# Transformer layer: cross-attention, relative self-attention and ternary feed-forward

A Trainium2 kernel in raw Bass, and a series of changes to it. Each change is traced through the code, then its result is given.

The kernel first prepares folded cross-attention weights and runs cross-attention over batch pairs. It then runs a `dense` pass over 128-row tiles, in which each call works on tile `t` (projections), tile `t - 1` (self-attention) and tile `t - 2` (feed-forward). Each engine has its own `dense` function in raw program order, and explicit semaphores with counts that grow by tile are all that orders the engines. PSUM is shared by name: `ws`, `wr` and `ww` hold projections and transposes, `scores_ps` holds attention scores, relative terms and context, and `u_ps` holds turned weights and the feed-forward output. The feed-forward weights are made ternary in eight pieces during the first two calls and turned in sixteen `turn_w` groups placed between the other tensor work.

## The inputs

The reference program's inputs, by name, type and shape:

~~~text
x: float32 [16, 64, 512]
ctx_768: float32 [16, 1601, 384]
L0_xattn_ln1_g: float32 [512]
L0_xattn_ln1_b: float32 [512]
L0_xattn_ln2_g: float32 [384]
L0_xattn_ln2_b: float32 [384]
L0_xattn_Wq: float32 [512, 512]
L0_xattn_bq: float32 [512]
L0_xattn_Wk: float32 [384, 512]
L0_xattn_bk: float32 [512]
L0_xattn_Wv: float32 [384, 512]
L0_xattn_bv: float32 [512]
L0_xattn_Wo: float32 [512, 512]
L0_xattn_bo: float32 [512]
L0_attn_Wq: float32 [512, 512]
L0_attn_bq: float32 [512]
L0_attn_Wk: float32 [512, 512]
L0_attn_bk: float32 [512]
L0_attn_Wv: float32 [512, 512]
L0_attn_bv: float32 [512]
L0_attn_Wo: float32 [512, 512]
L0_attn_bo: float32 [512]
L0_attn_rel_emb: float32 [1023, 32]
L0_ffn_W1: float32 [2048, 512]
L0_ffn_b1: float32 [2048]
L0_ffn_W2: float32 [512, 2048]
L0_ffn_b2: float32 [512]
~~~

## The kernel

This version passes the check below. Parts that the changes do not touch are left out, as marked.

~~~python
from contextlib import ExitStack
import concourse.bass as bass
from concourse import mybir
F32 = mybir.dt.float32
F16 = mybir.dt.float16
BF16 = mybir.dt.bfloat16
ALU = mybir.AluOpType
ACT = mybir.ActivationFunctionType
AX = mybir.AxisListType
P = 128
def build_program(nc, A, out, dump=None):
    B, L, D = A["x"].shape
    _, S, DC = A["ctx_768"].shape
    E = A["L0_xattn_Wq"].shape[1]
    ROWS = B * L
    NT = ROWS // P
    KD, KC, KE = D // P, DC // P, E // P
    FT = S // P
    TAIL = S - FT * P
    NJ = FT + 1
    GROUPS = [range(0, 4), range(4, 9), range(9, NJ)]
    NG = len(GROUPS)
    GROUP_OF = {j: g for g, js in enumerate(GROUPS) for j in js}
    BANKT = 512 // L
    SCALE = float(E) ** -0.5
    EPS = 1e-5
    ctx = ExitStack()
    with ctx:
        def sb(name, shape, dt=F32, stack=ctx):
            return stack.enter_context(nc.sbuf_tensor(name, shape, dt))
        def sem(name):
            return ctx.enter_context(nc.semaphore(name))
        bank = [ctx.enter_context(nc.psum_tensor(f"bank{i}", [P, 512], F32)) for i in range(2)]
        scores_ps = [ctx.enter_context(nc.psum_tensor(f"scores_ps{i}", [P, 1024], F32)) for i in range(2)]
        u_ps = ctx.enter_context(nc.psum_tensor("u_ps", [P, 512], F32))
        max_ps = ctx.enter_context(nc.psum_tensor("max_ps", [P, 512], F32))
        ones_f = sb("ones_f", [P, P])
        ident_f = sb("ident_f", [P, P])
        ident_h = sb("ident_h", [P, P], F16)
        ones_h = sb("ones_h", [P, P], F16)
        minus_half = sb("minus_half", [P, 16])
        x_sb = sb("x_sb", [P, NT, D])
        VEC = {}
# ... lines 44 to 49 left out
        NVEC = rows
        vec = sb("vec", [P, NVEC])
        vec_s = sb("vec_s", [P, NVEC])
        def cols(key, c):
            return vec_s[:, VEC[key][0] + c:VEC[key][0] + c + 1]
        def col(key, c):
            return vec[:, VEC[key][0] + c:VEC[key][0] + c + 1]
# ... lines 57 to 63 left out
        AREA = 173 * 1024 + 288
        area = sb("area", [P, AREA // 4])
        def carve(at, shape, dt=F32):
            size = 1
            for n in shape[1:]:
                size *= n
            size *= mybir.dt.size(dt)
            assert at % 4 == 0 and at + size <= AREA, (at, size)
            v = area[0:shape[0], at // 4:(at + size + 3) // 4]
            v = v if dt == F32 else v.bitcast(dt)
            if len(shape) > 2:
                letters = "abcde"[:len(shape) - 1]
                v = v.rearrange(f"p ({' '.join(letters)}) -> p {' '.join(letters)}", **{l: n for l, n in zip(letters[1:], shape[2:])})
            return v, at + (size + 3) // 4 * 4
# ... lines 78 to 86 left out
        DENSE_KEPT = at
# ... lines 88 to 96 left out
        F = A["L0_ffn_b1"].shape[0]
        KF = F // P
        H = D // A["L0_attn_rel_emb"].shape[1]
        DH = D // H
        HC = P // DH
        HP = H // 2
        REL = 2 * L
        MAXP = (A["L0_attn_rel_emb"].shape[0] + 1) // 2
# ... lines 105 to 111 left out
        DENSE_BIG = at
        WPIECE = 4 * F // 4
# ... lines 114 to 119 left out
        NPART = 3
# ... lines 121 to 163 left out
        psb, at = carve(at, [P, H, L])
        ptT, at = carve(at, [P, HP, P])
        ctxT, at = carve(at, [P, KD, P])
        zn, at = carve(at, [P, D])
        zh, at = carve(at, [P, KD, P], F16)
        zl, at = carve(at, [P, KD, P], F16)
        wneg, _ = carve(at, [P, WPIECE], F16)
        wter = [carve(at + (i + 1) * WPIECE * 2, [P, WPIECE], F16)[0] for i in range(3)]
        gf, at = carve(at, [P, KF, P])
        gh, at = carve(at, [P, KF, P], F16)
        gl, at = carve(at, [P, KF, P], F16)
        xb2, at = carve(at, [P, D])
        ot, at = carve(at, [P, D])
        xc, at = carve(at, [P, D])
# ... lines 178 to 181 left out
        wraw += early_wraw
        def sm(a, n=1):
            return small[:, a:a + n]
        STAT1, MV1, VE1, RS1, STAT2, MV2, VE2, RS2 = 0, 6, 8, 9, 10, 16, 18, 19
        WSUM, WSCALE, WTHR, WNTHR, BMAX, FS, FINV, BEXP = 20, 28, 30, 32, 39, 40, 41, 42
        ksc = sm(48, KD)
        skew = nc.dram_tensor("skew", (P, H * REL), F32, kind="Internal").ap()
        ws, wr, ww = bank[0], bank[1], max_ps
        gbank = [scores_ps[1][:, 0:512], scores_ps[1][:, 512:1024]]
        names = """consts_ready ident_ready vec_loaded vec_T vec_ready wq_loaded wk_loaded
            ln_stat ln_aggr ln_var ln_rstd ln_done xT_ready yT_out prep_ps prep_out uc_ready a_fp32 a_part
            xvo_loaded wo_ps wo_out sel_ready raw_tail_zero bn_done aggr_done var_ready negmu_ready rstd_ready nb_ready xn_done hi_ready lo_ready
            tp_ready evac_done score_done max_a max_b max_tail max_all maxT_ready maxq_ready maxbc_ready maxbc_copied
            sub_done exp_done ph_ready pl_ready pv_done rz_ready c_ready out_stored
            dense_loaded rows_loaded abv_loaded zeros_done rel_ps rel_step ab_step wsum_done wthr_ready neg_done ter_done turned_w_ps turned_w
# ... lines 197 to 204 left out
        x_loaded = [sem(f"x_loaded{h}") for h in range(2)]
        wsum_loaded = [sem(f"wsum_loaded{i}") for i in range(4)]
        wraw_loaded = [sem(f"wraw_loaded{i}") for i in range(4)]
        acur_loaded = [sem(f"acur_loaded{u}") for u in range(2)]
        ctx_in = A["ctx_768"]
        NAF = NPART * (KC + 1)
        tb = [scores_ps[0][:, 0:512], scores_ps[0][:, 512:1024], scores_ps[1][:, 0:512], scores_ps[1][:, 512:1024]]
        xb3 = [bank[0], bank[1], max_ps]
        OUT_WKT = KE
        OUT_WQT = OUT_WKT + KE
        OUT_S = OUT_WQT + KE
        OUT_T = OUT_S + KE
        OUT_QK = OUT_T + KD
        OUT_UC = OUT_QK + 1
        OUT_C = OUT_UC + 1
        XVO_TURNED, XVO_ROW = KE, KE + KC + 1
        WO_OUT = KE
        XVO_EARLY = KE + 2
        EXTRA = {0: ("fold", 0, tb[2], ("a_fp32", KC + 1)),
                 2: ("fold", 1, tb[3], ("a_fp32", KC + 1)),
                 4: ("xvo", XVO_EARLY, u_ps, ("wo_out", WO_OUT + XVO_EARLY - 2)),
                 6: ("fold", 2, tb[2], ("a_fp32", NAF + 1)),
                 8: ("xvo", XVO_EARLY + 1, tb[3], ("a_fp32", NAF + 2)),
                 10: ("fold", 3, u_ps, ("wo_out", WO_OUT + XVO_EARLY)),
                 12: ("xvo", XVO_EARLY + 2, tb[2], ("a_fp32", NAF + 3))}
        FBANK = [wr, ww, wr, ww]
        TURN_AT = [{"k": [0], "relative": [1], "values": [2, 3]},
                   {"scores": [4], "xattn_o": [5], "y_turn": [6], "q": [7], "k": [8], "relative": [9], "att_turn": [10, 11],
                    "values": [12], "att_values": [13], "att_o": [14, 15]}]
        W_BUF = [0, 1, 2, 3, 0, 1, 0, 1]
        W_BEFORE = {4: 0, 5: 1, 6: 4, 7: 5}
        NW = 8
        def w_piece(i):
            if i < NW // 2:
                return A["L0_ffn_W1"].rearrange("(c p) e -> p c e", p=P)[:, 4 * i:4 * i + 4, :]
            return A["L0_ffn_W2"].rearrange("(c p) e -> p c e", p=P)[:, i - 4:i - 3, :]
        def before(k, u):
            return (k, 0) if u == 1 else (k - 1, 1)
        def after(k, u):
            return (k, 1) if u == 0 else (k + 1, 0)
        def turned(u, j):
            return bank[(u + j) % 2][:, 0:KC * P].bitcast(F16).rearrange("p (h c k) -> p h c k", h=2, c=KC)
        PV_AT = {j: (2, [j + 5]) for j in range(8)}
        PV_AT |= {9: (1, [0, 1]), 10: (1, [2]), 11: (1, [3]), 12: (1, [4])}
        def back(k, u, d):
            return (k, u) if d == 0 else back(*before(k, u), d - 1)
        def at_least(eng, semaphore, value):
            if not (isinstance(value, int) and value <= 0):
                eng.wait_ge(semaphore, value)
        def wait_alone(eng, semaphore, value):
            eng.wait_ge(s["ident_ready"], 1)
            eng.wait_ge(semaphore, value)
        out_rows = out.rearrange("b l d -> (b l) d")
        def rows(t):
            return slice(t * P, (t + 1) * P) if isinstance(t, int) else bass.ds(t * P, P)
        def tile(t):
            return x_sb[:, t, :] if isinstance(t, int) else x_sb[:, bass.ds(t, 1), :].squeeze(1)
# ... lines 262 to 272 left out
        def _(sp):
# ... lines 274 to 295 left out
            def load_a(n, u):
                sp.dma_start(acur[u][:, :, :], a_all[:, n, :, :] if isinstance(n, int) else
                             a_all[:, bass.ds(n, 1), :, :].squeeze(1)).then_inc(acur_loaded[u], 16)
# ... lines 299 to 321 left out
            for h in range(HC):
                sp.dma_start(rel_rows[:, h, :], A["L0_attn_rel_emb"][first_rel:first_rel + REL, :]).then_inc(s["rows_loaded"], 16)
            for dst, key in ((xbo, "xattn_bo"), (abo, "attn_bo"), (fb2, "ffn_b2")):
                sp.dma_start(dst, A["L0_" + key].partition_broadcast(P)).then_inc(s["rows_loaded"], 16)
            def more_for_sum(g):
                load_for_sum(4 + g)
                if g == NG - 1:
                    load_for_sum(NW - 1)
            load_next(1, 0, more_for_sum)
            load_next(1, 1)
            sp.wait_ge(s["wsum_done"], NW)
            for dst, key in ((awq, "attn_Wq"), (awk, "attn_Wk"), (awv, "attn_Wv"), (awo, "attn_Wo")):
                sp.dma_start(dst, A["L0_" + key].rearrange("(c p) e -> p c e", p=P)).then_inc(s["dense_loaded"], 16)
# ... lines 335 to 338 left out
            def load_w(i):
                if i in W_BEFORE:
                    sp.wait_ge(s["ter_done"], W_BEFORE[i] + 1)
                src = w_piece(i)
                sp.dma_start(wraw[W_BUF[i]].rearrange("p (c e) -> p c e", c=src.shape[1]), src).then_inc(wraw_loaded[W_BUF[i]], 16)
            for i in range(4):
                load_w(i)
            sp.wait_ge(s["xb_ready"], 1)
            sp.dma_start(abv, A["L0_attn_bv"].partition_broadcast(P)).then_inc(s["abv_loaded"], 16)
            for i in range(4, 6):
                load_w(i)
            def skew_store(t):
                at_least(sp, s["radd_done"], t)
                sp.wait_ge(s["g_taken"], KD * (t + 1))
                sp.dma_start(skew, gs.rearrange("p h r -> p (h r)")).then_inc(s["g_stored"], 16)
            def skew_load(t):
                sp.wait_ge(s["g_stored"], 16 * (t + 1))
                for v in range(2):
                    src = bass.AP(tensor=skew.tensor, offset=v * L * H * REL + L - 1, ap=[[H * REL - 1, L], [REL, H], [1, L]])
                    sp.dma_start(rsk[v * L:(v + 1) * L, :, :], src).then_inc(s["r_loaded"], 16)
            def store(t):
                wait_alone(sp, s["out_ready"], t + 1)
                sp.dma_start(out_rows[rows(t), :], ot).then_inc(s["stored"], 16)
            def dense(t, c1, c2, c3):
                if c1:
                    skew_store(t)
# ... lines 365 to 370 left out
            run_dense(sp, dense)
            sp.wait_ge(s["stored"], 16 * NT)
        @block.gpsimd
        def _(pool):
# ... lines 375 to 384 left out
            for i in range(4):
                sl = slice(NT // 2 * (i % 2), NT // 2 * (i % 2 + 1))
                pool.wait_ge(s["ln_var"], i + 1)
                pool.tensor_tensor(ln_r[:, sl], ln_ve[:, sl], minus_half[:, 0:NT // 2], ALU.pow).then_inc(s["ln_rstd"], 1)
            def rstd(k, u, g):
                n = 2 * k + u
# ... lines 391 to 401 left out
            def p_low(k, u):
                n = 2 * k + u
                pool.wait_ge(s["ph_ready"], n + 1)
                pool.tensor_tensor(pl[u][:, :, :], pf[u][:, :, :], ph[u][:, :, :], ALU.subtract).then_inc(s["pl_ready"], 1)
            def step(k, u, first=False, last=False):
                for j in range(NJ):
                    low_part(k, u, j)
# ... lines 409 to 425 left out
            def pw(a, b, t, var, done):
                pool.wait_ge(s[var], t + 1)
                pool.tensor_tensor(sm(b), sm(a), minus_half[:, 0:1], ALU.pow).then_inc(s[done], 1)
            pool.wait_ge(s["c_ready"], B)
            pool.affine_select(out=anti_f[:, :], in_=ones_f[:, :], compare_op=ALU.is_equal, fill=0.0, base=-(P - 1),
                               pattern=[[1, P]], channel_multiplier=1).then_inc(s["rel_step"], 1)
            pool.wait_ge(s["rel_step"], 1)
            pool.wait_ge(s["rows_loaded"], 16 * (HC + 3))
            pool.tensor_tensor(xbo, xbo, xvo_bias, ALU.add).then_inc(s["xb_ready"], 1)
            pool.wait_ge(s["xb_ready"], 1)
            def with_bias(ts):
                for t in ts:
                    pool.tensor_tensor(x_sb[:, t, :], x_sb[:, t, :], xbo, ALU.add).then_inc(s["xb_ready"], 1)
            with_bias([0])
            pool.memset(kbd, 0.0).then_inc(s["zeros_done"], 1)
            pool.memset(vbd, 0.0).then_inc(s["zeros_done"], 1)
            def dense(t, c1, c2, c3):
                if c1:
                    pw(VE1, RS1, t, "va1", "rs1")
                if isinstance(t, int) and t == 0:
                    with_bias(range(1, NT))
                if c2:
                    pw(VE2, RS2, t - 1, "va2", "rs2")
                    pool.wait_ge(s["ao_taken"], t)
                    at_least(pool, s["out_ready"], t - 1)
                    pool.tensor_tensor(xb2, zc, fb2, ALU.add).then_inc(s["xb2_ready"], 1)
            run_dense(pool, dense)
        @block.scalar
        def _(act):
            act.wait_ge(s["ident_ready"], 1)
            act.copy(ident_h[:, :], ident_f[:, :]).then_inc(s["ident_ready"], 1)
            act.copy(ones_h[:, :], ones_f[:, :]).then_inc(s["ident_ready"], 1)
            act.wait_ge(s["vec_ready"], 2)
            for e in range(KE):
                act.wait_ge(s["prep_ps"], e + 1)
                act.copy(wkT[:, e, 0:DC], tb[e][:, 0:DC]).then_inc(s["prep_out"], 1)
            for e in range(KE):
                act.wait_ge(s["prep_ps"], KE + e + 1)
                act.copy(wqT[:, e, :], tb[e]).then_inc(s["prep_out"], 1)
            act.wait_ge(s["prep_ps"], 2 * KE + 2)
            for e in range(KE):
                act.activation(wkT[:, e, DC:DC + 1], u_ps[:, e:e + 1], ACT.Identity, bias=col("xattn_bk", e), scale=1.0).then_inc(s["prep_out"], 1)
            act.wait_ge(s["prep_ps"], 2 * KE + 2)
            for e in range(KE):
                act.activation(t_vec[:, e:e + 1], u_ps[:, KE + e:KE + e + 1], ACT.Identity, bias=col("xattn_bq", e), scale=1.0).then_inc(s["prep_out"], 1)
            for c in range(KD):
                act.wait_ge(s["prep_ps"], 2 * KE + 3 + c)
                act.activation(wqk[:, c, :], tb[c][:, 0:DC + 1], ACT.Identity, bias=0.0, scale=col("xattn_ln1_g", c)).then_inc(s["prep_out"], 1)
            act.wait_ge(s["prep_ps"], 2 * KE + KD + 4)
            act.copy(u_const[:, :], u_ps[:, 8:8 + KC]).then_inc(s["prep_out"], 1)
            act.copy(c_const[:, :], u_ps[:, 16:17]).then_inc(s["prep_out"], 1)
            def rows_out(h):
                for t in range(NT // 2 * h, NT // 2 * (h + 1)):
                    act.wait_ge(s["xT_ready"], t + 1)
                    act.copy(yT_all[:, :, t * P:(t + 1) * P], xb3[t % 3][:, :].rearrange("p (c r) -> p c r", c=KD)).then_inc(s["yT_out"], 1)
            def parts_out(h, part, cs=range(KC + 1)):
                HB = 512 // L
                for c in cs:
                    act.wait_ge(s["a_fp32"], NAF * h + (KC + 1) * part + c + 1)
                    if c < KC:
                        dst = a_all[:, h * HB:(h + 1) * HB, KC * part + c, :]
                        act.copy(dst, a_f[:, c, :].rearrange("p (b l) -> p b l", l=L)).then_inc(s["a_part"], 1)
                    else:
                        r = slice((0, 64, 96)[part], P)
# ... lines 490 to 576 left out
            def row_exp(t):
                act.wait_ge(s["rowsub_done"], t + 1)
                act.activation(psb, ssb, ACT.Exp, bias=0.0, scale=1.0).then_inc(s["rowexp_done"], 1)
            def pt_out(t):
                for i in range(2):
                    act.wait_ge(s["pt_ps"], 2 * t + i + 1)
                    at_least(act, s["ctx_ps"], 2 * t)
                    act.copy(ptT[:, 4 * i:4 * i + 4, :].rearrange("p a b -> p (a b)"), gbank[i]).then_inc(s["pt_taken"], 1)
            def yT_out(t):
                act.wait_ge(s["yT_ps"], t + 1)
                at_least(act, s["v2_ps"], t)
                act.copy(yT.rearrange("p a b -> p (a b)"), ws[:, :]).then_inc(s["yT_taken"], 1)
            def q_out(t):
                act.wait_ge(s["q2_ps"], t + 1)
                for m in range(KD):
                    act.activation(q2T[:, m, :], wr[:, m * P:(m + 1) * P], ACT.Identity, bias=col("attn_bq", m), scale=1.0).then_inc(s["q2_taken"], 1)
            def k_out(t):
                if isinstance(t, int) and t == 0:
                    act.wait_ge(s["zeros_done"], 2)
                    act.wait_ge(s["small_done"], 1)
                act.wait_ge(s["k2_ps"], t + 1)
                for m in range(KD):
                    for h in range(HC):
                        act.activation(kbd[h * DH:(h + 1) * DH, m, :, h, :],
                                       ww[h * DH:(h + 1) * DH, m * P:(m + 1) * P].rearrange("p (b j) -> p b j", b=2), ACT.Identity,
                                       bias=ksc[h * DH:(h + 1) * DH, m:m + 1], scale=DH ** -0.5).then_inc(s["k2_taken"], 1)
            def g_out(t, cs):
                for c in cs:
                    act.wait_ge(s["g_ps"], KD * t + c + 1)
                    if c == cs[0]:
                        at_least(act, s["g_stored"], 16 * t)
                    act.copy(gs[:, HC * c:HC * (c + 1), :].rearrange("p a b -> p (a b)"), gbank[c % 2]).then_inc(s["g_taken"], 1)
            def z_out(t):
                act.wait_ge(s["zT_ps"], t + 1)
                at_least(act, s["f_ps"], 4 * t)
                act.copy(zh.rearrange("p a b -> p (a b)"), ww[:, :]).then_inc(s["zh_taken"], 1)
            def turned_out(t, place):
                if not isinstance(t, int) or t > 1:
                    return
                for g in TURN_AT[t].get(place, []):
                    act.wait_ge(s["turned_w_ps"], g + 1)
                    i, half = g // 2, g % 2
                    src = u_ps[:, :].bitcast(F16)
                    if i < NW // 2:
                        act.copy(w1T[:, 2 * half:2 * half + 2, 4 * i * P:4 * (i + 1) * P], src.rearrange("p (o f) -> p o f", o=2)).then_inc(s["turned_w"], 1)
                    else:
                        act.copy(w2T[:, 8 * half:8 * half + 8, (i - 4) * P:(i - 3) * P], src.rearrange("p (f o) -> p f o", f=8)).then_inc(s["turned_w"], 1)
            def dense(t, c1, c2, c3):
                turned_out(t, "scores")
# ... lines 626 to 635 left out
                    row_exp(t - 1)
                if c1:
                    q_out(t)
                    turned_out(t, "q")
                    k_out(t)
                    turned_out(t, "k")
                    g_out(t, range(KD))
                turned_out(t, "relative")
                if c2:
                    pt_out(t - 1)
                for place in ("att_turn", "values", "att_values", "att_o"):
                    turned_out(t, place)
            run_dense(act, dense)
        @block.tensor
        def _(pe):
# ... lines 651 to 684 left out
            def turn_rows(h):
                for t in range(NT // 2 * h, NT // 2 * (h + 1)):
                    pe.wait_ge(s["ln_done"], NT + t + 1)
                    at_least(pe, s["yT_out"], t - 2)
                    for c in range(KD):
# ... lines 690 to 765 left out
            def turn_max(k, u):
                pe.wait_ge(s["max_all"], 2 * k + u + 1)
                pe.transpose(max_ps[:, 0:P], mx[:, :], ident_f[:, :]).then_inc(s["maxT_ready"], 1)
# ... lines 769 to 818 left out
            def small_sums():
                pe.wait_ge(s["rel_step"], 1)
                pe.wait_ge(s["rows_loaded"], 16 * (HC + 3))
                pe.matmul(wr[:, 0:REL], rel_rows.rearrange("r h d -> r (h d)"), anti_f[:, :], start=True, stop=True).then_inc(s["rel_ps"], 1)
                pe.wait_ge(s["wsum_done"], NW)
                pe.matmul(ww[:, 0:NW], ones_f[:, :], sm(WSUM, NW), start=True, stop=True).then_inc(s["rel_ps"], 1)
                pe.wait_ge(s["ab_step"], 1)
                pe.transpose(gbank[0][0:1, 0:P], sm(BMAX), ident_f[:, :]).then_inc(s["rel_ps"], 1)
                pe.wait_ge(s["ab_step"], 2)
                pe.matmul(gbank[1][:, 0:2], ones_f[0:1, :], small[0:1, 44:46], start=True, stop=True).then_inc(s["rel_ps"], 1)
            def turn_w(t, place):
                if not isinstance(t, int) or t > 1:
                    return
                for g in TURN_AT[t].get(place, []):
                    i, half = g // 2, g % 2
                    pe.wait_ge(s["ter_done"], i + 1)
                    at_least(pe, s["turned_w"], g)
                    for b in range(8):
                        at = (b % 4) * D + (2 * half + b // 4) * P if i < NW // 2 else (8 * half + b) * P
                        ins = pe.transpose(u_ps[:, b * P // 2:(b + 1) * P // 2].bitcast(F16), wter[i % 3][:, at:at + P], ident_h[:, :])
                    ins.then_inc(s["turned_w_ps"], 1)
            def xattn_o(t):
                pe.wait_ge(s["c2_ready"], t + 1)
                at_least(pe, s["ao_taken"], t - 1)
                for c in range(KC):
                    ins = pe.matmul(ws[:, :], c2T[:, c, :], xwvo[:, c, :], start=(c == 0), stop=(c == KC - 1))
                ins.then_inc(s["o_ps"], 1)
            def att_scores(t):
                pe.wait_ge(s["k2_taken"], KD * HC * (t + 1))
                pe.wait_ge(s["q2_taken"], KD * (t + 1))
                at_least(pe, s["ctx_taken"], 4 * t)
                for c in range(KD):
                    for v in range(2):
                        ins = pe.matmul(scores_ps[0][v * L:(v + 1) * L, c * HC * L:(c + 1) * HC * L], q2T[:, c, v * L:(v + 1) * L],
                                        kbd[:, c, v, :, :].rearrange("p h j -> p (h j)"), start=True, stop=True)
                ins.then_inc(s["s_ps"], 1)
            def ffn_in(t, f4s):
                for f4 in f4s:
                    if f4 == 0:
                        pe.wait_ge(s["zT_taken"], t + 1)
                    if f4 >= 2:
                        pe.wait_ge(s["gelu_done"], KF * t + 4 * (f4 - 1))
                    for f in range(4):
                        for c in range(KD):
                            for z in (zh, zl):
                                ins = pe.matmul(FBANK[f4][:, f * P:(f + 1) * P], w1T[:, c, (4 * f4 + f) * P:(4 * f4 + f + 1) * P], z[:, c, :],
                                                start=(c == 0 and z is zh), stop=(c == KD - 1 and z is zl))
                    ins.then_inc(s["f_ps"], 1)
            def att_turn(t):
                pe.wait_ge(s["pn_done"], t + 1)
                for i in range(2):
                    for q in range(4):
                        hp = 4 * i + q
                        ins = pe.transpose(gbank[i][:, q * P:(q + 1) * P], psb[:, 2 * hp:2 * hp + 2, :].rearrange("p a b -> p (a b)"), ident_f[:, :])
                    ins.then_inc(s["pt_ps"], 1)
# ... lines 874 to 878 left out
            def ffn_out(t, half):
                pe.wait_ge(s["gl_ready%d" % half], t + 1)
                if half == 0:
                    at_least(pe, s["out_ready"], t)
                for f in range(KF // 2 * half, KF // 2 * (half + 1)):
                    for g in (gh, gl):
                        ins = pe.matmul(u_ps[:, :], g[:, f, :], w2T[:, f, :], start=(f == 0 and g is gh), stop=(f == KF - 1 and g is gl))
                if half == 1:
                    ins.then_inc(s["out_ps"], 1)
            def att_values(t):
                pe.wait_ge(s["pt_taken"], 2 * (t + 1))
                pe.wait_ge(s["v2_taken"], 4 * (t + 1))
                for i in range(2):
# ... lines 892 to 895 left out
                    ins.then_inc(s["ctx_ps"], 1)
            def q_or_k(t, dst, w, done, c3):
                pe.wait_ge(s["yT_taken"], t + 1)
                if c3:
# ... lines 900 to 906 left out
                for c in range(KD):
                    ins = pe.matmul(ws[:, :], ctxT[:, c, :], awo[:, c, :], start=(c == 0), stop=(c == KD - 1))
                ins.then_inc(s["ao_ps"], 1)
            def relative(t):
                pe.wait_ge(s["q2_taken"], KD * (t + 1))
                at_least(pe, s["pt_taken"], 2 * (t - 1))
                for c in range(KD):
                    if c >= 2:
                        pe.wait_ge(s["g_taken"], KD * t + c - 1)
                    pe.matmul(gbank[c % 2], q2T[:, c, :], relbd.rearrange("p h r -> p (h r)"), start=True, stop=True).then_inc(s["g_ps"], 1)
            def values(t):
                for c in range(KD):
                    ins = pe.matmul(wr[:, :], yT[:, c, :], awv[:, c, :], start=(c == 0), stop=(c == KD - 1))
                ins.then_inc(s["v2_ps"], 1)
            def z_turn(t):
                pe.wait_ge(s["z_ready"], t + 1)
                for c in range(KD):
                    ins = pe.transpose(ww[:, c * P:(c + 1) * P], zn[:, c * P:(c + 1) * P], ident_f[:, :])
                ins.then_inc(s["zT_ps"], 1)
            def dense(t, c1, c2, c3):
                if c2:
                    att_scores(t - 1)
                turn_w(t, "scores")
                if c1:
                    xattn_o(t)
                if isinstance(t, int) and t == 0:
                    small_sums()
                turn_w(t, "xattn_o")
                if c3:
                    z_turn(t - 2)
                    if isinstance(t, int) and t == 2:
                        pe.wait_ge(s["turned_w"], 2 * NW)
                    ffn_in(t - 2, range(3))
                if c1:
                    pe.wait_ge(s["o_taken"], t + 1)
                    y_turn(t)
# ... lines 943 to 949 left out
                    q_or_k(t, wr, awq, "q2_ps", c3)
                    turn_w(t, "q")
                    q_or_k(t, ww, awk, "k2_ps", c3)
                    turn_w(t, "k")
                if c3:
                    ffn_out(t - 2, 0)
                if c1:
                    relative(t)
                turn_w(t, "relative")
                if c2:
                    if c1:
                        pe.wait_ge(s["g_taken"], KD * (t + 1))
                    att_turn(t - 1)
                turn_w(t, "att_turn")
                if c1:
                    values(t)
                turn_w(t, "values")
                if c2:
                    att_values(t - 1)
                turn_w(t, "att_values")
                if c3:
# ... lines 971 to 976 left out
        def _(dve):
# ... lines 978 to 989 left out
            def variances(k, u, g):
                n, js = 2 * k + u, GROUPS[g]
                sl = slice(js[0], js[-1] + 1)
                dve.wait_ge(s["aggr_done"], NJ * n + js[-1] + 1)
                dve.tensor_scalar(nb[u][:, sl], mv[u][:, sl, 0], -1.0, None, ALU.mult).then_inc(s["negmu_ready"], 1)
                dve.tensor_scalar(ve[u][:, sl], mv[u][:, sl, 1], EPS, None, ALU.add).then_inc(s["var_ready"], 1)
            def early_stats():
                dve.wait_ge(s["raw_tail_zero"], 3)
# ... lines 998 to 1002 left out
            dve.tensor_copy(vec[:, :], max_ps[:, 0:NVEC]).then_inc(s["vec_ready"], 1)
            dve.tensor_scalar(vec_s[:, :], max_ps[:, 0:NVEC], SCALE, None, ALU.mult).then_inc(s["vec_ready"], 1)
            dve.memset(mx[:, L:P], 0.0).then_inc(s["raw_tail_zero"], 1)
            for u in range(2):
# ... lines 1007 to 1044 left out
            def leave(h, part, cs=range(KC + 1)):
                HB = 512 // L
# ... lines 1047 to 1063 left out
            def tiles_of(u, lo, hi):
                return scores_ps[u][:, lo * L:hi * L].rearrange("p (t q) -> p q t", q=L)
# ... lines 1066 to 1131 left out
            K = B // 2 - 1
# ... lines 1133 to 1139 left out
            def link2(ins):
                chain[0] += 1
                ins.then_inc(s["ab2_step"], 1)
                dve.wait_ge(s["ab2_step"], chain[0])
            def small_values():
                dve.wait_ge(s["rel_ps"], 3)
                dve.tensor_reduce(small[0:1, 44:45], gbank[0][0:1, 0:P], AX.X, ALU.max).then_inc(s["inv_step"], 1)
                dve.tensor_reduce(small[0:1, 45:46], gbank[0][0:1, 0:P], AX.X, ALU.max).then_inc(s["inv_step"], 1)
                dve.wait_ge(s["inv_step"], 2)
                dve.tensor_scalar(ksc[:, :], vec[:, VEC["attn_bk"][0]:VEC["attn_bk"][0] + KD], DH ** -0.5, None, ALU.mult).then_inc(s["ab_step"], 1)
                for w in range(2):
                    link2(dve.tensor_reduce(sm(WSCALE + w), ww[:, NW // 2 * w:NW // 2 * (w + 1)], AX.X, ALU.add))
                link2(dve.tensor_scalar(sm(WTHR, 2), sm(WSCALE, 2), 1.0 / (F * D), 1e-8, ALU.mult, ALU.max))
                dve.tensor_scalar(sm(WNTHR, 2), sm(WTHR, 2), -0.5, None, ALU.mult).then_inc(s["wthr_ready"], 1)
                dve.wait_ge(s["wthr_ready"], 1)
                dve.tensor_scalar(sm(WTHR, 2), sm(WTHR, 2), 0.5, None, ALU.mult).then_inc(s["wthr_ready"], 1)
                dve.wait_ge(s["rel_ps"], 4)
                INT = mybir.dt.int32
                link2(dve.tensor_scalar(sm(BEXP), gbank[1][:, 0:1], float(D), None, ALU.add))
                link2(dve.tensor_scalar(sm(BEXP).bitcast(INT), sm(BEXP).bitcast(INT), 0x7F800000, None, ALU.bitwise_and))
                link2(dve.tensor_scalar(sm(FS).bitcast(INT), sm(BEXP).bitcast(INT), -1.0, float((127 + 14 + 127) << 23), ALU.mult, ALU.add))
                link2(dve.tensor_scalar(sm(FINV).bitcast(INT), sm(BEXP).bitcast(INT), 1.0, float(-(14 << 23)), ALU.mult, ALU.add))
                link2(dve.memset(relbd, 0.0))
                for h in range(HC - 1):
                    link2(dve.tensor_copy(relbd[h * DH:(h + 1) * DH, h, :], wr[h * DH:(h + 1) * DH, 0:REL]))
                dve.tensor_copy(relbd[(HC - 1) * DH:, HC - 1, :], wr[(HC - 1) * DH:, 0:REL]).then_inc(s["small_done"], 1)
            def ternary(i):
                dve.wait_ge(s["wthr_ready"], 2)
                dve.wait_ge(wraw_loaded[W_BUF[i]], 16 * (W_BUF[:i + 1].count(W_BUF[i])))
                at_least(dve, s["ter_done"], i)
                dve.tensor_scalar(wneg, wraw[W_BUF[i]], sm(WNTHR + i // 4), None, ALU.is_lt).then_inc(s["neg_done"], 1)
                dve.wait_ge(s["neg_done"], i + 1)
                at_least(dve, s["turned_w_ps"], 2 * (i - 2))
                dve.scalar_tensor_tensor(out=wter[i % 3], in0=wraw[W_BUF[i]], scalar=sm(WTHR + i // 4), in1=wneg, op0=ALU.is_gt,
                                         op1=ALU.subtract).then_inc(s["ter_done"], 1)
            dve.wait_ge(s["c_ready"], B)
            dve.wait_ge(s["pl_ready"], B)
            dve.tensor_reduce(sm(BMAX), vec[:, VEC["ffn_b1"][0]:VEC["ffn_b1"][0] + KF], AX.X, ALU.max, apply_absolute_value=True).then_inc(s["ab_step"], 1)
            def c2(t):
                at_least(dve, s["o_ps"], t)
                src = cT[:, :, t * P:(t + 1) * P] if isinstance(t, int) else cT[:, :, bass.ds(t * P, P)]
                dve.tensor_copy(c2T, src).then_inc(s["c2_ready"], 1)
            def layer_norm(t, src, dst, stat, mvc, vec_, rsc, names):
                a, b, c_, d_, e_ = names
                dve.bn_stats(sm(stat, 6), src).then_inc(s[a], 1)
                wait_alone(dve, s[a], t + 1)
                dve.bn_aggr(sm(mvc, 2), sm(stat, 6)).then_inc(s[b], 1)
                dve.wait_ge(s[b], t + 1)
                dve.tensor_scalar(sm(vec_), sm(mvc + 1), EPS, None, ALU.add).then_inc(s[c_], 1)
                dve.wait_ge(s[d_], t + 1)
                dve.tensor_scalar(dst, src, sm(mvc), sm(rsc), ALU.subtract, ALU.mult).then_inc(s[e_], 1)
            def softmax_a(t):
                dve.wait_ge(s["s_ps"], t + 1)
                at_least(dve, s["rowexp_done"], t)
                dve.tensor_scalar(ssb.rearrange("p a b -> p (a b)"), scores_ps[0][:, :], 1e5, -1e5, ALU.min, ALU.max).then_inc(s["clip_done"], 1)
                dve.wait_ge(s["clip_done"], t + 1)
                dve.wait_ge(s["r_loaded"], 32 * (t + 1))
                dve.tensor_tensor(ssb, ssb, rsk, ALU.add).then_inc(s["radd_done"], 1)
                dve.wait_ge(s["radd_done"], t + 1)
                dve.tensor_reduce(rows16[:, 0, :], ssb, AX.X, ALU.max).then_inc(s["rowmax_done"], 1)
                dve.wait_ge(s["rowmax_done"], t + 1)
                dve.tensor_tensor(ssb, ssb, rows16[:, 0, :].unsqueeze(2).to_broadcast([P, H, L]), ALU.subtract).then_inc(s["rowsub_done"], 1)
            def softmax_b(t):
                dve.wait_ge(s["rowexp_done"], t + 1)
                dve.tensor_reduce(rows16[:, 1, :], psb, AX.X, ALU.add).then_inc(s["rowsum_done"], 1)
                dve.wait_ge(s["rowsum_done"], t + 1)
                def lk(ins, i):
                    ins.then_inc(s["s_step"], 1)
                    dve.wait_ge(s["s_step"], 5 * t + i)
                lk(dve.reciprocal(rows16[:, 2, :], rows16[:, 1, :]), 1)
                lk(dve.tensor_tensor(rows16[:, 3, :], rows16[:, 1, :], rows16[:, 2, :], ALU.mult), 2)
                lk(dve.tensor_scalar(rows16[:, 3, :], rows16[:, 3, :], 1e-8, None, ALU.add), 3)
                lk(dve.reciprocal(rows16[:, 4, :], rows16[:, 3, :]), 4)
                lk(dve.tensor_tensor(rows16[:, 4, :], rows16[:, 4, :], rows16[:, 2, :], ALU.mult), 5)
                dve.tensor_tensor(psb, psb, rows16[:, 4, :].unsqueeze(2).to_broadcast([P, H, L]), ALU.mult).then_inc(s["pn_done"], 1)
            def x1(t):
                dve.wait_ge(s["xb_ready"], t + 2)
                dve.wait_ge(s["o_ps"], t + 1)
                dve.tensor_tensor(xc, tile(t), ws[:, :], ALU.add).then_inc(s["o_taken"], 1)
                dve.wait_ge(s["o_taken"], t + 1)
                dve.tensor_tensor(tile(t), xc, abo, ALU.add).then_inc(s["x1_step"], 1)
                layer_norm(t, xc, yn, STAT1, MV1, VE1, RS1, ("st1", "ag1", "va1", "rs1", "y_ready"))
            def x2(t):
                dve.wait_ge(s["x1_step"], t + 1)
                dve.wait_ge(s["ao_ps"], t + 1)
                at_least(dve, s["xb2_ready"], t)
                dve.tensor_tensor(zc, tile(t), ws[:, :], ALU.add).then_inc(s["ao_taken"], 1)
                dve.wait_ge(s["ao_taken"], t + 1)
                layer_norm(t, zc, zn, STAT2, MV2, VE2, RS2, ("st2", "ag2", "va2", "rs2", "z_ready"))
            def gelu_parts(t, half):
                sl = slice(KF // 2 * half, KF // 2 * (half + 1))
                dve.wait_ge(s["gelu_done"], KF * t + KF // 2 * (half + 1))
                if half == 0:
                    at_least(dve, s["out_ps"], t)
                dve.tensor_scalar(gh[:, sl, :], gf[:, sl, :], sm(FS), None, ALU.mult).then_inc(s["gh_ready"], 1)
                dve.wait_ge(s["gh_ready"], 2 * t + half + 1)
                dve.scalar_tensor_tensor(out=gl[:, sl, :], in0=gf[:, sl, :], scalar=sm(FS), in1=gh[:, sl, :], op0=ALU.mult,
                                         op1=ALU.subtract).then_inc(s["gl_ready%d" % half], 1)
            def ctx_out(t):
                dve.wait_ge(s["ctx_ps"], 2 * (t + 1))
                pv = scores_ps[0][:, :].rearrange("p (hc two r) -> p two hc r", two=2, r=P)
                for v in range(2):
                    for b2 in range(2):
                        dve.tensor_copy(ctxT[v * L:(v + 1) * L, :, b2 * L:(b2 + 1) * L],
                                        pv[b2 * L:(b2 + 1) * L, v, :, b2 * L:(b2 + 1) * L]).then_inc(s["ctx_taken"], 1)
            def v_out(t):
                dve.wait_ge(s["v2_ps"], t + 1)
                src = wr[:, :].rearrange("p (hp v d) -> p hp v d", v=2, d=DH)
                bias = abv.rearrange("p (hp v d) -> p hp v d", v=2, d=DH)
                for v in range(2):
                    for b2 in range(2):
                        r = slice(b2 * L, (b2 + 1) * L)
                        dve.tensor_tensor(vbd[v * L:(v + 1) * L, :, b2, v, :], src[r, :, v, :], bias[r, :, v, :],
                                          ALU.add).then_inc(s["v2_taken"], 1)
            def z_low(t):
                dve.wait_ge(s["zh_taken"], t + 1)
                dve.tensor_tensor(zl.rearrange("p a b -> p (a b)"), ww[:, :], zh.rearrange("p a b -> p (a b)"), ALU.subtract).then_inc(s["zT_taken"], 1)
            def result(t):
                dve.wait_ge(s["out_ps"], t + 1)
                dve.wait_ge(s["xb2_ready"], t + 1)
                at_least(dve, s["stored"], 16 * t)
                dve.scalar_tensor_tensor(out=ot, in0=u_ps[:, :], scalar=sm(FINV), in1=xb2, op0=ALU.mult, op1=ALU.add).then_inc(s["out_ready"], 1)
            def dense(t, c1, c2_, c3):
                first = t if isinstance(t, int) and t < 2 else None
                if c3:
                    z_low(t - 2)
                if c1:
                    x1(t)
                if first == 0:
                    small_values()
                if c1 and not (isinstance(t, int) and t == NT - 1):
                    c2(t + 1)
                if c2_:
                    softmax_a(t - 1)
                if first is not None:
                    ternary(4 * first)
                if c3:
                    gelu_parts(t - 2, 0)
                    gelu_parts(t - 2, 1)
                if c2_:
                    softmax_b(t - 1)
                if first is not None:
                    ternary(4 * first + 1)
                if first == 1:
                    ternary(6)
                if c2_:
                    ctx_out(t - 1)
                if first == 0:
                    dve.wait_ge(s["zeros_done"], 2)
                    dve.wait_ge(s["abv_loaded"], 16)
                if c1:
                    v_out(t)
                if first == 0:
                    ternary(2)
                    ternary(3)
                if c3:
                    result(t - 2)
                if first == 1:
                    ternary(7)
                if c2_:
                    x2(t - 1)
            c2(0)
            run_dense(dve, dense)
def kernel(**inputs):
    import numpy as _np
    import concourse.bacc as _bacc
# ... lines 1306 to 1309 left out
    for name, a in inputs.items():
        a = _np.ascontiguousarray(a)
        arrays[f"in_{name}_dram"] = a
        args[name] = nc.dram_tensor(f"in_{name}_dram", a.shape, _mybir.dt.from_np(a.dtype), kind="ExternalInput").ap()
    out = nc.dram_tensor("out_dram", inputs["x"].shape, _mybir.dt.float32, kind="ExternalOutput").ap()
# ... lines 1315 to 1317 left out
~~~

## The check

Each version is built for the chip and then run in the instruction-level simulator with its race detector on. The run must end, and the outputs must be finite and agree with the reference within bounds. A version can fail by a data race (a PSUM bank conflict among them), a semaphore race, a deadlock, NaN or inf, wrong values, a read of memory that it has not written, or a refusal by the build. The simulator fills memory that was never written with NaN and refuses most reads of bytes that still belong to an earlier tile.

## Change 1, to the kernel above

~~~diff
--- before.py
+++ after.py
@@ -167,8 +167,10 @@
         zn, at = carve(at, [P, D])
         zh, at = carve(at, [P, KD, P], F16)
         zl, at = carve(at, [P, KD, P], F16)
-        wneg, _ = carve(at, [P, WPIECE], F16)
-        wter = [carve(at + (i + 1) * WPIECE * 2, [P, WPIECE], F16)[0] for i in range(3)]
+        wneg, wter = [None, None], [None, None]
+        for i in range(2):
+            wneg[i], _ = carve(at + 8192 * i, [P, WPIECE], F16)
+            wter[i], _ = carve(at + 8192 * i + 4096, [P, WPIECE], F16)
         gf, at = carve(at, [P, KF, P])
         gh, at = carve(at, [P, KF, P], F16)
         gl, at = carve(at, [P, KF, P], F16)
@@ -436,6 +438,11 @@
             def with_bias(ts):
                 for t in ts:
                     pool.tensor_tensor(x_sb[:, t, :], x_sb[:, t, :], xbo, ALU.add).then_inc(s["xb_ready"], 1)
+            def negative(i):
+                pool.wait_ge(s["wthr_ready"], 2)
+                pool.wait_ge(wraw_loaded[W_BUF[i]], 16 * (W_BUF[:i + 1].count(W_BUF[i])))
+                at_least(pool, s["ter_done"], i - 1)
+                pool.tensor_scalar(wneg[i % 2], wraw[W_BUF[i]], sm(WNTHR + i // 4), None, ALU.is_lt).then_inc(s["neg_done"], 1)
             with_bias([0])
             pool.memset(kbd, 0.0).then_inc(s["zeros_done"], 1)
             pool.memset(vbd, 0.0).then_inc(s["zeros_done"], 1)
@@ -443,7 +450,12 @@
                 if c1:
                     pw(VE1, RS1, t, "va1", "rs1")
                 if isinstance(t, int) and t == 0:
+                    for i in range(4):
+                        negative(i)
                     with_bias(range(1, NT))
+                if isinstance(t, int) and t == 1:
+                    for i in range(4, NW):
+                        negative(i)
                 if c2:
                     pw(VE2, RS2, t - 1, "va2", "rs2")
                     pool.wait_ge(s["ao_taken"], t)
@@ -835,7 +847,7 @@
                     at_least(pe, s["turned_w"], g)
                     for b in range(8):
                         at = (b % 4) * D + (2 * half + b // 4) * P if i < NW // 2 else (8 * half + b) * P
-                        ins = pe.transpose(u_ps[:, b * P // 2:(b + 1) * P // 2].bitcast(F16), wter[i % 3][:, at:at + P], ident_h[:, :])
+                        ins = pe.transpose(u_ps[:, b * P // 2:(b + 1) * P // 2].bitcast(F16), wter[i % 2][:, at:at + P], ident_h[:, :])
                     ins.then_inc(s["turned_w_ps"], 1)
             def xattn_o(t):
                 pe.wait_ge(s["c2_ready"], t + 1)
@@ -915,6 +927,7 @@
                         pe.wait_ge(s["g_taken"], KD * t + c - 1)
                     pe.matmul(gbank[c % 2], q2T[:, c, :], relbd.rearrange("p h r -> p (h r)"), start=True, stop=True).then_inc(s["g_ps"], 1)
             def values(t):
+                pe.wait_ge(s["q2_taken"], KD * (t + 1))
                 for c in range(KD):
                     ins = pe.matmul(wr[:, :], yT[:, c, :], awv[:, c, :], start=(c == 0), stop=(c == KD - 1))
                 ins.then_inc(s["v2_ps"], 1)
@@ -1164,13 +1177,9 @@
                     link2(dve.tensor_copy(relbd[h * DH:(h + 1) * DH, h, :], wr[h * DH:(h + 1) * DH, 0:REL]))
                 dve.tensor_copy(relbd[(HC - 1) * DH:, HC - 1, :], wr[(HC - 1) * DH:, 0:REL]).then_inc(s["small_done"], 1)
             def ternary(i):
-                dve.wait_ge(s["wthr_ready"], 2)
-                dve.wait_ge(wraw_loaded[W_BUF[i]], 16 * (W_BUF[:i + 1].count(W_BUF[i])))
-                at_least(dve, s["ter_done"], i)
-                dve.tensor_scalar(wneg, wraw[W_BUF[i]], sm(WNTHR + i // 4), None, ALU.is_lt).then_inc(s["neg_done"], 1)
                 dve.wait_ge(s["neg_done"], i + 1)
-                at_least(dve, s["turned_w_ps"], 2 * (i - 2))
-                dve.scalar_tensor_tensor(out=wter[i % 3], in0=wraw[W_BUF[i]], scalar=sm(WTHR + i // 4), in1=wneg, op0=ALU.is_gt,
+                at_least(dve, s["turned_w_ps"], 2 * (i - 1))
+                dve.scalar_tensor_tensor(out=wter[i % 2], in0=wraw[W_BUF[i]], scalar=sm(WTHR + i // 4), in1=wneg[i % 2], op0=ALU.is_gt,
                                          op1=ALU.subtract).then_inc(s["ter_done"], 1)
             dve.wait_ge(s["c_ready"], B)
             dve.wait_ge(s["pl_ready"], B)
@@ -1267,8 +1276,6 @@
                     x1(t)
                 if first == 0:
                     small_values()
-                if c1 and not (isinstance(t, int) and t == NT - 1):
-                    c2(t + 1)
                 if c2_:
                     softmax_a(t - 1)
                 if first is not None:
@@ -1280,22 +1287,21 @@
                     softmax_b(t - 1)
                 if first is not None:
                     ternary(4 * first + 1)
-                if first == 1:
-                    ternary(6)
+                    ternary(4 * first + 2)
                 if c2_:
                     ctx_out(t - 1)
                 if first == 0:
                     dve.wait_ge(s["zeros_done"], 2)
                     dve.wait_ge(s["abv_loaded"], 16)
+                    ternary(3)
                 if c1:
                     v_out(t)
-                if first == 0:
-                    ternary(2)
-                    ternary(3)
                 if c3:
                     result(t - 2)
                 if first == 1:
                     ternary(7)
+                if c1 and not (isinstance(t, int) and t == NT - 1):
+                    c2(t + 1)
                 if c2_:
                     x2(t - 1)
             c2(0)
~~~

The change moves the `wneg` computation from the vector engine to a new gpsimd function `negative`, gives `wneg` and `wter` two buffers each, adds a `q2_taken` wait to `values`, and reorders the `ternary` and `c2` calls. Two things are to be checked: whether each `wneg` and `wter` buffer is rewritten only after its last reader finishes, and whether the new waits on `neg_done`, `ter_done` and `turned_w_ps` form no cycle.

Pool's `negative(i)` fills `wneg[i % 2]`, last read by `ternary(i - 2)`. Its wait `at_least(pool, s["ter_done"], i - 1)` counts ternaries 0 to i - 2. `ternary(i)` fills `wter[i % 2]`, last read by the groups of piece i - 2, numbers 2i - 4 and 2i - 3, and `turned_w_ps` at `2 * (i - 1)` counts both. Its `neg_done` wait at i + 1 covers `wneg`, and `wraw` too, since Pool waited for that load. Each buffer is rewritten after its last reader.

At t = 0, negatives 2 and 3 need ternaries 0 and 1. `ternary(2)` needs groups 0 and 1, and `ternary(3)` groups 2 and 3, which follow `values(0)`. `x1(1)` needs `with_bias`, behind `negative(3)`, which needs `ter_done` 2, `wthr_ready` 2 and the load of piece 3, none of which needs `x1(1)`.

At t = 1, `ternary(4)` needs group 5 behind `xattn_o(1)`, whose `c2(1)` was issued at t = 0. Ternaries 5, 6 and 7 need groups up to 7, 9 and 11; from the vector engine `att_turn(0)` itself waits only for `softmax_b(0)`, issued before `ternary(5)`. Group 12 needs `ternary(6)`, issued before `ctx_out(0)`. Every wait points backwards, so no circle closes.

Verdict: it passes the check.

Result: the version passed the check.

## Change 2, to the kernel above

~~~diff
--- before.py
+++ after.py
@@ -228,7 +228,7 @@
                  10: ("fold", 3, u_ps, ("wo_out", WO_OUT + XVO_EARLY)),
                  12: ("xvo", XVO_EARLY + 2, tb[2], ("a_fp32", NAF + 3))}
         FBANK = [wr, ww, wr, ww]
-        TURN_AT = [{"k": [0], "relative": [1], "values": [2, 3]},
+        TURN_AT = [{"k": [0], "relative": [1, 2], "values": [3]},
                    {"scores": [4], "xattn_o": [5], "y_turn": [6], "q": [7], "k": [8], "relative": [9], "att_turn": [10, 11],
                     "values": [12], "att_values": [13], "att_o": [14, 15]}]
         W_BUF = [0, 1, 2, 3, 0, 1, 0, 1]
@@ -913,8 +913,12 @@
                 for c in range(KD):
                     if c >= 2:
                         pe.wait_ge(s["g_taken"], KD * t + c - 1)
-                    pe.matmul(gbank[c % 2], q2T[:, c, :], relbd.rearrange("p h r -> p (h r)"), start=True, stop=True).then_inc(s["g_ps"], 1)
+                    for h in range(HC):
+                        r = slice(h * DH, (h + 1) * DH)
+                        ins = pe.matmul(gbank[c % 2][:, h * REL:(h + 1) * REL], q2T[r, c, :], relbd[r, h, :], start=True, stop=True)
+                    ins.then_inc(s["g_ps"], 1)
             def values(t):
+                pe.wait_ge(s["q2_taken"], KD * (t + 1))
                 for c in range(KD):
                     ins = pe.matmul(wr[:, :], yT[:, c, :], awv[:, c, :], start=(c == 0), stop=(c == KD - 1))
                 ins.then_inc(s["v2_ps"], 1)
@@ -927,13 +931,14 @@
                 if c2:
                     att_scores(t - 1)
                 turn_w(t, "scores")
+                if c3:
+                    z_turn(t - 2)
                 if c1:
                     xattn_o(t)
                 if isinstance(t, int) and t == 0:
                     small_sums()
                 turn_w(t, "xattn_o")
                 if c3:
-                    z_turn(t - 2)
                     if isinstance(t, int) and t == 2:
                         pe.wait_ge(s["turned_w"], 2 * NW)
                     ffn_in(t - 2, range(3))
@@ -953,6 +958,8 @@
                     turn_w(t, "k")
                 if c3:
                     ffn_out(t - 2, 0)
+                if c1 and not c3:
+                    values(t)
                 if c1:
                     relative(t)
                 turn_w(t, "relative")
@@ -961,7 +968,7 @@
                         pe.wait_ge(s["g_taken"], KD * (t + 1))
                     att_turn(t - 1)
                 turn_w(t, "att_turn")
-                if c1:
+                if c1 and c3:
                     values(t)
                 turn_w(t, "values")
                 if c2:
~~~

The change splits each `relative` matmul into `HC` matmuls over `DH` partitions each, adds a `q2_taken` wait to `values`, and moves `z_turn`, `values` (where `c3` is false) and one `turn_w` group earlier. Two things are to be checked: whether the `HC` matmuls can write their column ranges of one `gbank` bank without colliding, and whether `q_out` has emptied `wr` before the moved `values` writes it.

For each `c` the new loop issues HC = 4 matmuls, all into `gbank[c % 2]`, at columns `h * REL` with REL = 128. Their operands `q2T[r, c, :]` and `relbd[r, h, :]` cover 32 partitions starting at 0, 32, 64 and 96, so each matmul sits on a different row tile of the array. `gbank[0]` is `scores_ps[1][:, 0:512]`, 2048 bytes per partition, which is one bank, and every matmul writes all 128 partitions of it.

Disjoint columns do not separate these writes. The Trainium skill (PSUM — Partial Sum Buffer) states that two TensorE writes from different row tiles of one tiling mode into one bank and quadrant collide, with an error from four fp32 columns upward. Only the last of the four carries `then_inc`, and none waits for the one before. At t = 0 and c = 0, the matmul for h = 1 meets the write of h = 0 in that bank.

On the other side, `q_out` raises `q2_taken` with each of its four reads of `wr`, and `values` waits for 4(t + 1). That place holds; the bank collision inside `relative` remains.

Verdict: it fails with a data race.

Result: the version failed with a data race.

~~~text
PsumBankConflict: PSUM bank conflict (core 0): PE WRITE(scores_ps1) and the earlier PE WRITE(scores_ps1) both use PSUM bank 4, partitions 0-31, and nothing orders them: the earlier instruction is PE instruction #6969 and engine PE is only synchronized with PE instructions through #6940. PSUM collision: two Tensor Engine matmuls from different row tiles (stationary operands at SBUF partitions 0 and 32, tiling mode 32x128) write the same PSUM bank quadrant (partitions 0-127 and 0-127) without ordering. The PE array runs different row tiles of one tiling mode concurrently; on trn2 this is NRT error 1004 (PSUM_COLLISION) at 4 or more fp32 columns per matmul and silently wrong sums at 1-2 columns. Order the two with a semaphore wait, or put them on different banks. (neuron-cc's scheduler fences such pairs, in a pass concourse does not run; Tile serializes the accesses to each PSUM bank.)
[cut]
~~~

## Change 3, on top of change 1

~~~diff
--- before.py
+++ after.py
@@ -927,7 +927,6 @@
                         pe.wait_ge(s["g_taken"], KD * t + c - 1)
                     pe.matmul(gbank[c % 2], q2T[:, c, :], relbd.rearrange("p h r -> p (h r)"), start=True, stop=True).then_inc(s["g_ps"], 1)
             def values(t):
-                pe.wait_ge(s["q2_taken"], KD * (t + 1))
                 for c in range(KD):
                     ins = pe.matmul(wr[:, :], yT[:, c, :], awv[:, c, :], start=(c == 0), stop=(c == KD - 1))
                 ins.then_inc(s["v2_ps"], 1)
@@ -940,13 +939,14 @@
                 if c2:
                     att_scores(t - 1)
                 turn_w(t, "scores")
+                if c3:
+                    z_turn(t - 2)
                 if c1:
                     xattn_o(t)
                 if isinstance(t, int) and t == 0:
                     small_sums()
                 turn_w(t, "xattn_o")
                 if c3:
-                    z_turn(t - 2)
                     if isinstance(t, int) and t == 2:
                         pe.wait_ge(s["turned_w"], 2 * NW)
                     ffn_in(t - 2, range(3))
~~~

The change removes the `q2_taken` wait from `values` and calls `z_turn(t - 2)` before `xattn_o(t)` instead of after `turn_w(t, "xattn_o")`. Two things are to be checked: whether an earlier wait on the tensor engine still orders `values` behind `q_out`'s reads of `wr`, and whether `z_turn` at its new place finds `ww` free and `z_ready` reachable without `xattn_o(t)`.

In `dense`, `relative(t)` and `values(t)` both stand under `if c1:`, with `relative(t)` first. Its opening line waits for `q2_taken` at `KD * (t + 1)`, which is 4(t + 1), and `q_out` raises that semaphore once with each of its four reads of `wr`. The tensor engine passes this line only when tile t's reads are finished, and `values(t)` is issued behind it.

The moved `z_turn(t - 2)` writes `ww`. `att_scores(t - 1)` above it waits for `k2_taken` at 16t, so `k_out(t - 1)` is done. `ffn_in` for tile t - 3 waited for `zT_taken`, which follows the reads of `z_out` and `z_low`. `z_ready` follows `gelu_parts(t - 3, 1)`, which waits for all sixteen of that tile's `gelu_done`.

`z_ready` at t - 1 comes from `x2(t - 2)`, in the previous vector call. `xattn_o(t)` itself waits for `ao_taken` at t - 1, raised by the first addition of `x2(t - 2)`. After that addition the one wait of `x2` still open on another engine is `rs2` from Pool, which answers `va2`. `xattn_o(t)` feeds none of this, so no circle forms.

Verdict: it passes the check.

Result: the version passed the check.

## Change 4, to the kernel above

~~~diff
--- before.py
+++ after.py
@@ -34,6 +34,7 @@
         scores_ps = [ctx.enter_context(nc.psum_tensor(f"scores_ps{i}", [P, 1024], F32)) for i in range(2)]
         u_ps = ctx.enter_context(nc.psum_tensor("u_ps", [P, 512], F32))
         max_ps = ctx.enter_context(nc.psum_tensor("max_ps", [P, 512], F32))
+        tb = [scores_ps[0][:, 0:512], scores_ps[0][:, 512:1024], scores_ps[1][:, 0:512], scores_ps[1][:, 512:1024]]
         ones_f = sb("ones_f", [P, P])
         ident_f = sb("ident_f", [P, P])
         ident_h = sb("ident_h", [P, P], F16)
@@ -187,6 +188,7 @@
         ksc = sm(48, KD)
         skew = nc.dram_tensor("skew", (P, H * REL), F32, kind="Internal").ap()
         ws, wr, ww = bank[0], bank[1], max_ps
+        rel_bank = [tb[2], tb[3], tb[0], tb[1]]
         gbank = [scores_ps[1][:, 0:512], scores_ps[1][:, 512:1024]]
         names = """consts_ready ident_ready vec_loaded vec_T vec_ready wq_loaded wk_loaded
             ln_stat ln_aggr ln_var ln_rstd ln_done xT_ready yT_out prep_ps prep_out uc_ready a_fp32 a_part
@@ -208,7 +210,6 @@
         acur_loaded = [sem(f"acur_loaded{u}") for u in range(2)]
         ctx_in = A["ctx_768"]
         NAF = NPART * (KC + 1)
-        tb = [scores_ps[0][:, 0:512], scores_ps[0][:, 512:1024], scores_ps[1][:, 0:512], scores_ps[1][:, 512:1024]]
         xb3 = [bank[0], bank[1], max_ps]
         OUT_WKT = KE
         OUT_WQT = OUT_WKT + KE
@@ -228,7 +229,7 @@
                  10: ("fold", 3, u_ps, ("wo_out", WO_OUT + XVO_EARLY)),
                  12: ("xvo", XVO_EARLY + 2, tb[2], ("a_fp32", NAF + 3))}
         FBANK = [wr, ww, wr, ww]
-        TURN_AT = [{"k": [0], "relative": [1], "values": [2, 3]},
+        TURN_AT = [{"k": [0], "relative": [1, 2], "values": [3]},
                    {"scores": [4], "xattn_o": [5], "y_turn": [6], "q": [7], "k": [8], "relative": [9], "att_turn": [10, 11],
                     "values": [12], "att_values": [13], "att_o": [14, 15]}]
         W_BUF = [0, 1, 2, 3, 0, 1, 0, 1]
@@ -600,12 +601,12 @@
                         act.activation(kbd[h * DH:(h + 1) * DH, m, :, h, :],
                                        ww[h * DH:(h + 1) * DH, m * P:(m + 1) * P].rearrange("p (b j) -> p b j", b=2), ACT.Identity,
                                        bias=ksc[h * DH:(h + 1) * DH, m:m + 1], scale=DH ** -0.5).then_inc(s["k2_taken"], 1)
-            def g_out(t, cs):
-                for c in cs:
-                    act.wait_ge(s["g_ps"], KD * t + c + 1)
-                    if c == cs[0]:
-                        at_least(act, s["g_stored"], 16 * t)
-                    act.copy(gs[:, HC * c:HC * (c + 1), :].rearrange("p a b -> p (a b)"), gbank[c % 2]).then_inc(s["g_taken"], 1)
+            def g_out(t):
+                act.wait_ge(s["g_ps"], HC * (t + 1))
+                at_least(act, s["g_stored"], 16 * t)
+                g4 = gs.rearrange("p (c h) r -> p c h r", h=HC)
+                for h in range(HC):
+                    act.copy(g4[:, :, h, :], rel_bank[h][:, :].rearrange("p (c r) -> p c r", r=REL)).then_inc(s["g_taken"], 1)
             def z_out(t):
                 act.wait_ge(s["zT_ps"], t + 1)
                 at_least(act, s["f_ps"], 4 * t)
@@ -639,7 +640,7 @@
                     turned_out(t, "q")
                     k_out(t)
                     turned_out(t, "k")
-                    g_out(t, range(KD))
+                    g_out(t)
                 turned_out(t, "relative")
                 if c2:
                     pt_out(t - 1)
@@ -910,11 +911,15 @@
             def relative(t):
                 pe.wait_ge(s["q2_taken"], KD * (t + 1))
                 at_least(pe, s["pt_taken"], 2 * (t - 1))
+                at_least(pe, s["clip_done"], t)
                 for c in range(KD):
-                    if c >= 2:
-                        pe.wait_ge(s["g_taken"], KD * t + c - 1)
-                    pe.matmul(gbank[c % 2], q2T[:, c, :], relbd.rearrange("p h r -> p (h r)"), start=True, stop=True).then_inc(s["g_ps"], 1)
+                    for h in range(HC):
+                        r = slice(h * DH, (h + 1) * DH)
+                        ins = pe.matmul(rel_bank[h][:, c * REL:(c + 1) * REL], q2T[r, c, :], relbd[r, h, :], start=True, stop=True)
+                        if c == KD - 1:
+                            ins.then_inc(s["g_ps"], 1)
             def values(t):
+                pe.wait_ge(s["q2_taken"], KD * (t + 1))
                 for c in range(KD):
                     ins = pe.matmul(wr[:, :], yT[:, c, :], awv[:, c, :], start=(c == 0), stop=(c == KD - 1))
                 ins.then_inc(s["v2_ps"], 1)
@@ -927,13 +932,14 @@
                 if c2:
                     att_scores(t - 1)
                 turn_w(t, "scores")
+                if c3:
+                    z_turn(t - 2)
                 if c1:
                     xattn_o(t)
                 if isinstance(t, int) and t == 0:
                     small_sums()
                 turn_w(t, "xattn_o")
                 if c3:
-                    z_turn(t - 2)
                     if isinstance(t, int) and t == 2:
                         pe.wait_ge(s["turned_w"], 2 * NW)
                     ffn_in(t - 2, range(3))
@@ -953,15 +959,17 @@
                     turn_w(t, "k")
                 if c3:
                     ffn_out(t - 2, 0)
+                if c1 and not c3:
+                    values(t)
                 if c1:
                     relative(t)
                 turn_w(t, "relative")
                 if c2:
                     if c1:
-                        pe.wait_ge(s["g_taken"], KD * (t + 1))
+                        pe.wait_ge(s["g_taken"], HC * (t + 1))
                     att_turn(t - 1)
                 turn_w(t, "att_turn")
-                if c1:
+                if c1 and c3:
                     values(t)
                 turn_w(t, "values")
                 if c2:
~~~

The change splits `relative` into matmuls over `DH` partitions with one bank of `rel_bank` per `h`, rewrites `g_out` to match, and moves `z_turn`, some `values` calls and one `turn_w` group earlier. Two things are to be checked: whether `scores_ps[0]` passes between `softmax_a`, `relative`, `g_out` and `att_scores` without overlap, and whether `skew_store`'s `g_taken` threshold equals the increments `g_out` now makes.

`rel_bank` gives h = 2 and 3 the two banks of `scores_ps[0]`, so each bank serves one row tile. `relative(t)` waits for `clip_done` at t, raised once `softmax_a(t - 1)` has read the scores that `att_scores(t - 1)` wrote earlier in the same call. `g_out` waits for `g_ps` at 4(t + 1), raised by each h's last matmul; the Trainium skill (PSUM — Partial Sum Buffer) has matmuls complete in program order. With `c2`, `g_taken` at `HC * (t + 1)` holds back `att_turn`, and so `att_values` and the next `att_scores`. At t = 0, group 2 at "relative" waits for `turned_w` at 2, whose second increment follows `g_out(0)` on a strict FIFO queue. `att_scores(t)` also waits for `ctx_taken` at 4t.

`g_out` makes HC = 4 copies, each raising `g_taken`, and together they fill all 16 heads of `gs`. With DH = 32 and D = 512, KD = HC = 4, so the `KD * (t + 1)` of `skew_store` equals the total.

The moved `values` opens with its own `q2_taken` wait, and `z_turn` follows the `k2_taken` wait of `att_scores`.

Verdict: it passes the check.

Result: the version passed the check.
